# A change to a kernel

A Trainium2 kernel in Tile for eight cores. Each change is traced through the code before it is run; then its result is given, and at the end why.

## The inputs

From the reference program:

~~~python
kernel_name = 'mk_xattn_ffn_d1_seqx_r8_dc7007'
~~~

The reference program's inputs, by name, type and shape, before any split over the cores:

~~~text
x: bfloat16 [32, 64, 256]
ctx_2048: bfloat16 [32, 64, 256]
L0_xattn_Wq: bfloat16 [64, 64]
L0_xattn_bq: bfloat16 [64]
L0_xattn_Wk: bfloat16 [64, 64]
L0_xattn_bk: bfloat16 [64]
L0_xattn_Wv: bfloat16 [64, 64]
L0_xattn_bv: bfloat16 [64]
L0_xattn_Wo: bfloat16 [64, 64]
L0_xattn_bo: bfloat16 [64]
L0_ffn_w1: bfloat16 [704, 256]
L0_ffn_w2: bfloat16 [256, 704]
L0_ffn_w3: bfloat16 [704, 256]
~~~

## The kernel

This version passes the check below.

~~~python
import math
import ml_dtypes
import numpy as np
import concourse.bass as bass
import concourse.tile as tile
from concourse import mybir
from concourse.kernels.custom_comms.operand import DstId, remote_transfer
from concourse.libnrt import (
    TRN2_NUM_CORES_PER_NODE,
    PhysicalAddress,
    get_dma_mask_from_physical,
    logical_to_physical_core_id,
)
F32 = mybir.dt.float32
BF16 = mybir.dt.bfloat16
F16 = mybir.dt.float16
ALU = mybir.AluOpType
ACTF = mybir.ActivationFunctionType
AX = mybir.AxisListType
NH, KC, T, C = 8, 8, 256, 64
HID = 704
HS = HID // 8
EPS = 1e-5
def input_shard_spec():
    ax = ("core_a", "core_b", "hbm")
    return {
        "x": (ax, None, None),
        "ctx_2048": (ax, None, None),
        "L0_ffn_w1": (ax, None),
        "L0_ffn_w3": (ax, None),
        "L0_ffn_w2": (None, ax),
    }
def _consts():
    inv = 1.0 / (10000.0 ** (np.arange(0, KC, 2, dtype=np.float32) / KC))
    ang = np.arange(T, dtype=np.float32)[None, :] * inv[:, None]
    cos, sin = np.cos(ang), np.sin(ang)
    r = np.arange(128) % 32
    f = r % 4
    qt = np.where((r < 16)[:, None], cos[f], sin[f])
    kt = np.where(((r // 8) % 2 == 0)[:, None], cos[f], sin[f])
    tabs = np.concatenate([qt, kt], axis=1).astype(np.float16)
    sel = np.zeros((2, 64, 256), np.float32)
    for h in range(NH):
        for rr in range(32):
            col = h * 32 + rr
            j = rr % 8
            for which in range(2):
                plain = (rr < 16) if which == 0 else ((rr // 8) % 2 == 0)
                if plain:
                    sel[which, h * 8 + j, col] = 1.0
                elif j < 4:
                    sel[which, h * 8 + j + 4, col] = -1.0
                else:
                    sel[which, h * 8 + j - 4, col] = 1.0
    pack = np.zeros((128, 1024), np.uint16)
    pack[0:64, 0:256] = sel[0].astype(ml_dtypes.bfloat16).view(np.uint16)
    pack[64:128, 0:256] = sel[1].astype(ml_dtypes.bfloat16).view(np.uint16)
    pack[:, 256:768] = tabs.view(np.uint16)
    pack[:, 768:896] = np.eye(128, dtype=np.float32).astype(ml_dtypes.bfloat16).view(np.uint16)
    pack[:, 896:1024] = np.eye(128, dtype=np.float16).view(np.uint16)
    return pack.view(ml_dtypes.bfloat16)
def kernel(tc, ins, outs):
    nc = tc.nc
    out = outs[0]
    pack_d = nc.inline_tensor(_consts(), "const_pack")
    ET = mybir.EngineType
    with (
        tc.sbuf_pool(name="cst", bufs=1) as cst,
        tc.sbuf_pool(name="wk", bufs=2) as wk,
        tc.sbuf_pool(name="pp", bufs=6) as ppool,
        tc.psum_pool(name="ps", bufs=1) as ps,
        tc.psum_pool(name="pso", bufs=1) as pso,
        tc.psum_pool(name="pss", bufs=3) as pss,
    ):
        xs = cst.tile([128, 2, T], BF16, name="xs")
        cs = cst.tile([128, 2, T], BF16, name="cs")
        pack = cst.tile([128, 1024], BF16, name="pack")
        wqk = cst.tile([128, 64], BF16, name="wqk")
        wvo = cst.tile([64, 2, 64], BF16, name="wvo")
        bqk = cst.tile([128, 1], BF16, name="bqk")
        bvo = cst.tile([128, 2], BF16, name="bvo")
        w13 = cst.tile([HS, 2, 256], BF16, name="w13")
        w2s = cst.tile([128, 2, HS], BF16, name="w2s")
        wmine = cst.tile([128, 608], BF16, name="wmine")
        wall = cst.tile([128, 8, 608], BF16, name="wall")
        wsum = cst.tile([128, 4], F32, name="wsum")
        wsums = cst.tile([128, 8, 4], F32, name="wsums")
        every = [cst.tile([128, 8, T], BF16, name=f"every{p}") for p in range(2)]
        mine = [cst.tile([128, T], BF16, name=f"mine{p}") for p in range(2)]
        cc_ctx = tc.collective(
            replica_groups=[list(range(8))],
            shared_outs=[wsums[:], wall[:], every[0][:], every[1][:]],
            sems=4,
        )
        def col(n):
            return ins[f"L0_xattn_{n}"][:].rearrange("(a b) -> a b", b=1)
        sel = pack[:, 0:256]
        tabs = pack[:, 256:768].bitcast(F16).rearrange("q (a t) -> q a t", a=2)
        idb = pack[:, 768:896]
        idh = pack[:, 896:1024].bitcast(F16)
        mhalf = cst.tile([128, 1], F32, name="mhalf")
        ones = cst.tile([128, 128], F32, name="ones")
        scr = cst.tile([128, 1], F32, name="scr")
        wrm = cst.tile([128, 512], BF16, name="wrm")
        v9a = [cst.tile([128, 4, NH, 9], BF16, name=f"v9_{a}") for a in range(2)]
        v9 = [v9a[b % 2][:, (b // 2) * 2 : (b // 2) * 2 + 2] for b in range(4)]
        woT = cst.tile([128, 128], F16, name="woT")
        po5 = pso.tile([128, 512], F32, name="po5")
        poall = po5[:, 0:288].rearrange("q (a b h c) -> q a b h c", a=2, b=2, h=NH)
        wd = po5[:, 0:288]
        wqs = cst.tile([128, 256], F16, name="wqs")
        wks = cst.tile([128, 256], BF16, name="wks")
        wvT = cst.tile([128, 64], BF16, name="wvT")
        bias = cst.tile([128, 4], F32, name="bias")
        bo2 = cst.tile([128, 1], F32, name="bo2")
        wm = cst.tile([128, 3], F32, name="wm")
        wsc = cst.tile([128, 3], F32, name="wsc")
        xn = [cst.tile([128, T], F16, name=f"xn{p}") for p in range(2)]
        on = [cst.tile([128, 2, 128], F16, name=f"on{p}") for p in range(2)]
        rdall = cst.tile([128, 64], F32, name="rdall")
        flag = cst.tile([1, 1], mybir.dt.int32, name="flag")
        ksc = cst.tile([128, 4, 2, 2, T], F16, name="ksc")
        vsc = cst.tile([128, 4, 2, NH, 9], BF16, name="vsc")
        kcur = cst.tile([128, 2, 2, T], F16, name="kcur")
        vcur = cst.tile([128, 2, NH, 9], BF16, name="vcur")
        osc = cst.tile([128, 4, 16, 8], F16, name="osc")
        def loads():
            nc.sync.dma_start(out=xs[:], in_=ins["x"].rearrange("(p a) c t -> (a c) p t", a=2))
            nc.scalar.dma_start(out=pack[:, 0:768], in_=pack_d[:, 0:768])
            nc.sync.dma_start(out=wqk[0:64, :], in_=ins["L0_xattn_Wq"][:, :])
            nc.sync.dma_start(out=wqk[64:128, :], in_=ins["L0_xattn_Wk"][:, :])
            nc.sync.dma_start(out=bqk[0:64, :], in_=col("bq"))
            nc.sync.dma_start(out=cs[:], in_=ins["ctx_2048"].rearrange("(p a) c t -> (a c) p t", a=2))
            nc.sync.dma_start(out=pack[:, 768:1024], in_=pack_d[:, 768:1024])
            nc.sync.dma_start(out=w13[:, 0, :], in_=ins["L0_ffn_w1"][:, :])
            nc.sync.dma_start(out=w13[:, 1, :], in_=ins["L0_ffn_w3"][:, :])
            nc.sync.dma_start(out=w2s[:], in_=ins["L0_ffn_w2"].rearrange("(k q) h -> q k h", q=128))
            nc.sync.dma_start(out=wvo[:, 1, :], in_=ins["L0_xattn_Wo"][:, :])
            nc.gpsimd.dma_start(out=bqk[64:128, :], in_=col("bk"))
            nc.gpsimd.dma_start(out=wvo[:, 0, :], in_=ins["L0_xattn_Wv"][:, :])
        def loads2():
            for i, n in enumerate(("bv", "bo")):
                for d in range(2):
                    nc.gpsimd.dma_start(out=bvo[d * 64 : d * 64 + 64, i : i + 1], in_=col(n))
        def fills():
            nc.vector.memset(wrm[:], 0.0)
            nc.vector.memset(mhalf[:], -0.5)
            nc.scalar.activation(out=scr[:], in_=mhalf[:], func=ACTF.Exp)
            nc.vector.memset(ones[:], 1.0)
            nc.vector.memset(wsum[:], 0.0)
            for a in range(2):
                nc.vector.memset(v9a[a][:], 1.0)
            nc.vector.memset(wmine[:], 0.0)
            nc.vector.memset(woT[:], 0.0)
        def ln_stats(src, nm):
            st = wk.tile([128, 6], F32, name="st" + nm)
            mv = wk.tile([128, 2], F32, name="mv" + nm)
            nc.vector.bn_stats(out=st[:], in_=src)
            nc.vector.bn_aggr(out=mv[:], in_=st[:])
            return mv
        def ln1_a(p):
            mv = ln_stats(xs[:, p, :], "1")
            ve = wk.tile([128, 1], F32, name="ve1")
            rs = wk.tile([128, 1], F32, name="rs1")
            nc.vector.tensor_scalar(out=ve[:], in0=mv[:, 1:2], scalar1=EPS, scalar2=None, op0=ALU.add)
            nc.gpsimd.tensor_tensor(out=rs[:], in0=ve[:], in1=mhalf[:], op=ALU.pow)
            return mv, rs
        def ln1_b(p, mv, rs, eng):
            eng.tensor_scalar(out=xn[p][:], in0=xs[:, p, :], scalar1=mv[:, 0:1], scalar2=rs[:], op0=ALU.subtract, op1=ALU.mult)
        def warm(n, dst=None):
            for _ in range(n):
                nc.tensor.matmul(wd if dst is None else dst, lhsT=wrm[:, 0:128], rhs=wrm[:, 0:288], start=True, stop=True)
        def prep_w(which, pq):
            w = slice(which * 64, which * 64 + 64)
            for d in range(2):
                nc.tensor.matmul(pq[d * 64 : d * 64 + 64, 0, 0:256], lhsT=wqk[w, :], rhs=sel[w, :], start=True, stop=True)
            nc.scalar.activation(out=(wks if which else wqs)[:], in_=pq[:, 0, 0:256], func=ACTF.Copy)
        def prep_b_mm(which, pq):
            w = slice(which * 64, which * 64 + 64)
            for j in range(2):
                nc.tensor.matmul(pq[:, 1, j : 1 + j], lhsT=sel[w, j * 128 : j * 128 + 128], rhs=bqk[w, :], start=True, stop=True)
        def prep_b(which, pq):
            nc.vector.tensor_copy(out=bias[:, which * 2 : which * 2 + 2], in_=pq[:, 1, 0:2])
        def prep_v():
            pwv = ps.tile([128, 64], F32, name="pwv", tag="m")
            for d in range(2):
                nc.tensor.matmul(pwv[d * 64 : d * 64 + 64, :], lhsT=wvo[:, 0, :], rhs=idb[0:64, 0:64], start=True, stop=True)
            nc.scalar.activation(out=wvT[:], in_=pwv[:], func=ACTF.Copy)
        strips = [[[cst.tile([128, 2, T], F16, name=f"st{p}{w}{j}") for j in range(2)] for w in range(2)] for p in range(2)]
        def rope_mm(dst, b, which, j):
            p, a = b // 2, b % 2
            s = slice(a * 64, a * 64 + 64)
            src = cs[s, p, :] if which else xn[p][s, :]
            nc.tensor.matmul(dst, lhsT=(wks if which else wqs)[s, j * 128 : j * 128 + 128], rhs=src, start=True, stop=True)
        def rope_fin(src, b, which, j):
            nc.vector.scalar_tensor_tensor(
                out=strips[b // 2][which][j][:, b % 2], in0=src, scalar=bias[:, which * 2 + j : which * 2 + j + 1],
                in1=tabs[:, which, :], op0=ALU.add, op1=ALU.mult,
            )
        pj = {}
        def rope_m(b, j):
            pj[b, j] = ps.tile([128, 2, T], F32, name="pj", tag="m")
            for which in (1, 0):
                rope_mm(pj[b, j][:, which, :], b, which, j)
        def rope_f(b, j):
            for which in (1, 0):
                rope_fin(pj[b, j][:, which, :], b, which, j)
        def rope(b, j):
            rope_m(b, j)
            rope_f(b, j)
        def vproj(a, pv):
            s = slice(a * 64, a * 64 + 64)
            for p in range(2):
                for st in range(2):
                    nc.tensor.matmul(pv[:, p * 2 + st, :], lhsT=cs[s, p, st * 128 : st * 128 + 128], rhs=wvT[s, :], start=True, stop=True)
            nc.vector.tensor_copy(
                out=v9a[a][:, :, :, 0:8], in_=pv.rearrange("q k (h c) -> q k h c", c=8),
            )
        pS, pe = {}, {}
        def scores(d):
            b, j = d // 2, d % 2
            for e in (2 * d, 2 * d + 1):
                pS[e] = pss.tile([128, 2, 2, T], F32, name="pS", tag="s")
            for st in range(2):
                for hl in range(4):
                    r = slice(hl * 32, hl * 32 + 32)
                    nc.tensor.matmul(
                        pS[2 * d + hl // 2][:, hl % 2, st, :], lhsT=strips[b // 2][1][j][r, b % 2, st * 128 : st * 128 + 128],
                        rhs=strips[b // 2][0][j][r, b % 2, :], start=True, stop=True, tile_position=(hl * 32, 0),
                    )
        def expo(e):
            pe[e] = ppool.tile([128, 2, 2, T], BF16, name="pe")
            nc.scalar.activation(out=pe[e][:], in_=pS[e][:], func=ACTF.Exp, scale=1.0 / math.sqrt(KC))
        def pv_mm(e):
            b, hp = e // 4, e % 4
            for hh in range(2):
                h = hp * 2 + hh
                for tt in range(2):
                    for st in range(2):
                        nc.tensor.matmul(
                            poall[:, b % 2, tt, h, :], lhsT=pe[e][:, hh, st, tt * 128 : tt * 128 + 128],
                            rhs=v9[b][:, st, h, :], start=st == 0, stop=st == 1,
                        )
        def normalise(b):
            p, a = b // 2, b % 2
            po = poall[:, a]
            rd = rdall[:, b * 16 : b * 16 + 16]
            nc.vector.reciprocal(out=rd, in_=po.rearrange("q a h c -> q (a h) c")[:, :, 8])
            for tt in range(2):
                nc.vector.tensor_tensor(
                    out=on[p][:, tt, a * 64 : a * 64 + 64].rearrange("q (h c) -> q h c", c=8),
                    in0=po[:, tt, :, 0:8],
                    in1=rd[:, tt * 8 : tt * 8 + 8].unsqueeze(2).broadcast_to([128, 8, 8]), op=ALU.mult,
                )
        def absmax(dst, src):
            nc.vector.tensor_reduce(out=dst, in_=src, axis=AX.X, op=ALU.max, apply_absolute_value=True)
        class Ffn:
            def __init__(f, p, aux):
                f.p, f.aux = p, aux
                def t(n, w, dt=F32, np_=128):
                    return cst.tile([np_, w], dt, name=f"{n}_{p}")
                f.oT = t("oT", T, F16)
                f.x1, f.xc, f.xq = t("x1", T), t("xc", T), t("xq", T, F16)
                f.sx, f.ss, f.ve, f.rs, f.am, f.ac, f.ra = (t(n, 1) for n in ("sx", "ss", "ve", "rs", "am", "ac", "ra"))
                f.c0, f.c1, f.rc, f.ec, f.t0, f.t1, f.rh, f.c2 = (t(n, 1) for n in ("c0", "c1", "rc", "ec", "t0", "t1", "rh", "c2"))
                f.sq = t("sq", T, BF16)
                f.xqT = cst.tile([128, 2, 128], BF16, name=f"xqT_{p}")
                f.g, f.mg = t("g", HID), t("mg", 2)
                f.th = [t(f"th{ch}", 352) for ch in range(2)]
                f.hq = t("hq", HID, F16)
                f.hqT = cst.tile([HS, 8, 128], BF16, name=f"hqT_{p}")
                f.p13, f.pth = {}, {}
            def o_tr(f, pool, tag, pt=None):
                f.pt = pool.tile([128, 2, 128], F16, name="ptO", tag=tag)[:] if pt is None else pt
                for tt in range(2):
                    nc.tensor.transpose(f.pt[:, tt, :], on[f.p][:, tt, :], idh)
            def o_evac(f, act):
                src = f.pt.rearrange("q a b -> q (a b)")
                if act:
                    nc.scalar.activation(out=f.oT[:], in_=src, func=ACTF.Copy)
                else:
                    nc.vector.tensor_copy(out=f.oT[:], in_=src)
            def proj(f, pool, tag, px=None):
                f.px = pool.tile([128, T], F32, name="px", tag=tag)[:] if px is None else px
                nc.tensor.matmul(f.px, lhsT=woT[:], rhs=f.oT[:], start=True, stop=True)
            def norm_a(f, fill=()):
                fill = iter(fill)
                step = lambda: next(fill, lambda: None)()
                nc.vector.scalar_tensor_tensor(out=f.x1[:], in0=f.px, scalar=bo2[:], in1=xs[:, f.p, :], op0=ALU.add, op1=ALU.add, accum_out=f.sx[:])
                step()
                nc.vector.tensor_scalar(out=f.xc[:], in0=f.x1[:], scalar1=float(T), scalar2=f.sx[:], op0=ALU.mult, op1=ALU.subtract)
                step()
                absmax(f.am[:], f.xc[:])
                step()
            def quant(f):
                nc.vector.tensor_scalar(out=f.xq[:], in0=f.xc[:], scalar1=f.ra[:], scalar2=1536.0, op0=ALU.mult, op1=ALU.add)
            def norm_b(f, part=False, fill=()):
                fill = iter(fill)
                step = lambda: next(fill, lambda: None)()
                nc.vector.tensor_scalar(
                    out=f.ac[:], in0=f.am[:], scalar1=1.0 / 127.0, scalar2=T * EPS * math.sqrt(EPS) / 127.0, op0=ALU.mult, op1=ALU.max
                )
                step()
                nc.vector.reciprocal(out=f.ra[:], in_=f.ac[:])
                step()
                if not part:
                    f.quant()
            def var(f):
                nc.scalar.activation(out=f.sq[:], in_=f.xc[:], func=ACTF.Square, accum_out=f.ss[:])
            def norm_c(f):
                g = nc.gpsimd
                g.tensor_scalar(out=f.ve[:], in0=f.ss[:], scalar1=1.0 / T, scalar2=EPS * T * T, op0=ALU.mult, op1=ALU.add)
                g.tensor_tensor(out=f.rs[:], in0=f.ve[:], in1=mhalf[:], op=ALU.pow)
                g.tensor_scalar(out=f.c0[:], in0=f.ac[:], scalar1=f.rs[:], scalar2=wm[:, 0:1], op0=ALU.mult, op1=ALU.mult)
                g.tensor_scalar(out=f.c1[:], in0=f.ac[:], scalar1=f.rs[:], scalar2=wm[:, 1:2], op0=ALU.mult, op1=ALU.mult)
                g.tensor_scalar(out=f.rc[:], in0=f.ve[:], scalar1=f.rs[:], scalar2=f.ra[:], op0=ALU.mult, op1=ALU.mult)
                g.tensor_scalar(out=f.ec[:], in0=f.rc[:], scalar1=wsc[:, 1:2], scalar2=EPS / 127.0, op0=ALU.mult, op1=ALU.mult)
            def x_tr(f, pool, tag, ptx=None):
                f.ptx = pool.tile([128, 2, 128], F16, name="ptx", tag=tag)[:] if ptx is None else ptx
                for dk in range(2):
                    nc.tensor.transpose(f.ptx[:, dk, :], f.xq[:, dk * 128 : dk * 128 + 128], idh)
            def x_evac(f, act=False):
                if act:
                    nc.scalar.activation(out=f.xqT[:], in_=f.ptx, func=ACTF.Copy, bias=-1536.0)
                    return
                nc.vector.tensor_scalar(out=f.xqT[:], in0=f.ptx, scalar1=-1536.0, scalar2=None, op0=ALU.add)
            def mm1(f, ch, which, own=False):
                if ch not in f.p13:
                    two = None if own else pss.tile([128, 2, 512], F32, name=f"p13_{ch}", tag="s")
                    f.p13[ch] = [ps.tile([128, 512], F32, name="p13m", tag="m")[:] if own else two[:, 0], None if own else two[:, 1]]
                if f.p13[ch][which] is None:
                    f.p13[ch][which] = pss.tile([128, 512], F32, name="p13u", tag="s")[:]
                for dk in range(2):
                    o = which * 176 + dk * 88
                    nc.tensor.matmul(
                        f.p13[ch][which][:, 0:352], lhsT=f.xqT[:, dk, :], rhs=wall[:, ch * 4 : ch * 4 + 4, o : o + 88],
                        start=dk == 0, stop=dk == 1,
                    )
            def silu(f, ch):
                nc.scalar.activation(out=f.th[ch][:], in_=f.p13[ch][0][:, 0:352], func=ACTF.Silu, scale=f.c0[:])
            def gate(f, ch):
                nc.vector.tensor_tensor(out=f.g[:, ch * 352 : ch * 352 + 352], in0=f.th[ch][:], in1=f.p13[ch][1][:, 0:352], op=ALU.mult)
            def gmax(f, ch):
                absmax(f.mg[:, ch : ch + 1], f.g[:, ch * 352 : ch * 352 + 352])
            def scale_a(f):
                nc.vector.tensor_scalar(out=f.t0[:], in0=f.mg[:, 0:1], scalar1=1.0 / 127.0, scalar2=f.ec[:], op0=ALU.mult, op1=ALU.max)
            def scale_b(f):
                nc.vector.tensor_scalar(out=f.t1[:], in0=f.mg[:, 1:2], scalar1=1.0 / 127.0, scalar2=f.t0[:], op0=ALU.mult, op1=ALU.max)
                nc.vector.reciprocal(out=f.rh[:], in_=f.t1[:])
            def hquant(f, ch, act):
                o = slice(ch * 352, ch * 352 + 352)
                if act:
                    nc.scalar.activation(out=f.hq[:, o], in_=f.g[:, o], func=ACTF.Copy, scale=f.rh[:], bias=1536.0)
                else:
                    nc.vector.tensor_scalar(out=f.hq[:, o], in0=f.g[:, o], scalar1=f.rh[:], scalar2=1536.0, op0=ALU.mult, op1=ALU.add)
            def c2s(f):
                nc.gpsimd.tensor_tensor(out=f.t0[:], in0=f.t1[:], in1=f.c1[:], op=ALU.mult)
                nc.gpsimd.tensor_tensor(out=f.c2[:], in0=f.t0[:], in1=wm[:, 2:3], op=ALU.mult)
            def h_tr(f, ch, pool, tag):
                f.pth[ch] = pool.tile([HS, 4, 128], F16, name="pth", tag=tag)
                for k in range(4):
                    kk = ch * 4 + k
                    nc.tensor.transpose(f.pth[ch][:, k, :], f.hq[:, kk * HS : kk * HS + HS], idh)
            def h_evac(f, ch, act):
                dst = f.hqT[:, ch * 4 : ch * 4 + 4, :]
                if act:
                    nc.scalar.activation(out=dst, in_=f.pth[ch][:], func=ACTF.Copy, bias=-1536.0)
                else:
                    nc.vector.tensor_scalar(out=dst, in0=f.pth[ch][:], scalar1=-1536.0, scalar2=None, op0=ALU.add)
            def mm2(f, ch, alt=False):
                if ch == 0:
                    f.py = pss.tile([128, T], F32, name="py", tag="s") if alt else ps.tile([128, T], F32, name="py", tag="m")
                for k in range(ch * 4, ch * 4 + 4):
                    nc.tensor.matmul(f.py[:], lhsT=f.hqT[:, k, :], rhs=wall[0:HS, k, 352:608], start=k == 0, stop=k == 7)
            def out(f):
                nc.vector.scalar_tensor_tensor(out=mine[f.p][:], in0=f.py[:], scalar=f.c2[:], in1=f.x1[:], op0=ALU.mult, op1=ALU.add)
        def wsum_local(cc):
            junk = wk.tile([128, 256], BF16, name="junk")
            for i in range(2):
                nc.scalar.activation(out=junk[0:HS, :], in_=w13[:, i, :], func=ACTF.Abs, accum_out=wsum[0:HS, i : i + 1])
            nc.vector.tensor_reduce(out=wsum[:, 2:3], in_=w2s[:].rearrange("q a b -> q (a b)"), axis=AX.X, op=ALU.add, apply_absolute_value=True)
            inc = cc.remote_dma_broadcast_einops(wsums[:], wsum[:], remote_sem=cc.sems[0], repeat="R p f -> S p R f")
            cc.wait_inc(cc.sems[0], inc, acquire=[wsums[:]])
        def wquant(cc):
            pw = po5[:, 288:512]
            nc.tensor.matmul(pw[:, 0:32], lhsT=ones[:], rhs=wsums[:].rearrange("q r f -> q (r f)"), start=True, stop=True)
            wt = wk.tile([128, 3], F32, name="wt")
            for d in range(2):
                nc.tensor.matmul(pw[d * 64 : d * 64 + 64, 64:128], lhsT=wvo[:, 1, :], rhs=idb[0:64, 0:64], start=True, stop=True)
            nc.vector.tensor_reduce(out=wt[:], in_=pw[:, 0:32].rearrange("q (r f) -> q f r", f=4)[:, 0:3, :], axis=AX.X, op=ALU.add)
            nc.vector.tensor_scalar(out=wm[:], in0=wt[:], scalar1=1.0 / (HID * 256), scalar2=EPS, op0=ALU.mult, op1=ALU.max)
            nc.vector.reciprocal(out=wsc[:], in_=wm[:])
            for d in range(2):
                s = slice(d * 64, d * 64 + 64)
                nc.vector.tensor_copy(out=woT[s, s], in_=pw[s, 64:128])
            yield
            for i in range(2):
                nc.gpsimd.tensor_scalar(out=w13[:, i, :], in0=w13[:, i, :], scalar1=wsc[0:HS, i : i + 1], scalar2=192.0, op0=ALU.mult, op1=ALU.add)
            f2 = w2s[:].rearrange("q a b -> q (a b)")
            nc.gpsimd.tensor_scalar(out=f2, in0=f2, scalar1=wsc[:, 2:3], scalar2=192.0, op0=ALU.mult, op1=ALU.add)
            yield
            nc.tensor.matmul(pw[:, 0:1], lhsT=woT[:], rhs=bvo[:, 0:1], start=True, stop=True)
            nc.vector.tensor_tensor(out=bo2[:], in0=pw[:, 0:1], in1=bvo[:, 1:2], op=ALU.add)
            f13 = w13[:].rearrange("q a b -> q (a b)")
            nc.vector.tensor_scalar(out=f13, in0=f13, scalar1=193.0, scalar2=191.0, op0=ALU.min, op1=ALU.max)
            nc.vector.tensor_scalar(out=f2, in0=f2, scalar1=193.0, scalar2=191.0, op0=ALU.min, op1=ALU.max)
            yield
            ptf = ps.tile([128, 512], F32, name="ptw", tag="m")
            pt = ptf[:].bitcast(BF16)
            for i in range(2):
                for dk in range(2):
                    o = i * 176 + dk * 88
                    nc.tensor.transpose(pt[:, o : o + 88], w13[:, i, dk * 128 : dk * 128 + 128], idb[0:HS, 0:HS])
            for dk in range(2):
                nc.tensor.transpose(pt[0:HS, 352 + dk * 128 : 352 + dk * 128 + 128], w2s[:, dk, :], idb)
            nc.vector.tensor_scalar(out=wmine[:, 0:352], in0=pt[:, 0:352], scalar1=-192.0, scalar2=None, op0=ALU.add)
            nc.vector.tensor_scalar(out=wmine[0:HS, 352:608], in0=pt[0:HS, 352:608], scalar1=-192.0, scalar2=None, op0=ALU.add)
            inc = cc.remote_dma_broadcast_einops(wall[:], wmine[:], remote_sem=cc.sems[1], repeat="R p f -> S p R f")
            cc.wait_inc(cc.sems[1], inc, acquire=[wall[:]])
            yield
        def guard():
            cl = wk.tile([128, 64], F32, name="cl")
            cnt = wk.tile([128, 1], F32, name="cnt")
            nc.gpsimd.tensor_scalar(out=cl[:], in0=rdall[:], scalar1=1e20, scalar2=1e-20, op0=ALU.min, op1=ALU.max)
            yield
            nc.vector.scalar_tensor_tensor(out=cl[:], in0=cl[:], scalar=1.0, in1=rdall[:], op0=ALU.mult, op1=ALU.is_equal, accum_out=cnt[:])
            yield
            nc.tensor.matmul(poall[0:1, 0, 0, 0, 0:1], lhsT=ones[:, 0:1], rhs=cnt[:], start=True, stop=True)
            yield
            nc.vector.tensor_scalar(out=flag[:], in0=poall[0:1, 0, 0, 0, 0:1], scalar1=-1.0, scalar2=8192.0, op0=ALU.mult, op1=ALU.add)
            yield
        def redo(f0, f1):
            sc = 1.0 / math.sqrt(KC)
            rsc = pss.tile([128, 2, 512], F32, name="rsc", tag="s")
            for b in range(4):
                for w in range(2):
                    for j in range(2):
                        nc.gpsimd.tensor_copy(out=ksc[:, b, w, j, :], in_=strips[b // 2][w][j][:, b % 2, :])
                nc.gpsimd.tensor_copy(out=vsc[:, b], in_=v9[b])
            with tc.For_i(0, 4, 1) as b:
                bs = bass.ds(b, 1)
                nc.vector.tensor_copy(out=kcur[:], in_=ksc[:, bs].squeeze(1))
                nc.vector.tensor_copy(out=vcur[:], in_=vsc[:, bs].squeeze(1))
                for h in range(NH):
                    j, r = h // 4, slice((h % 4) * 32, (h % 4) * 32 + 32)
                    for tt in range(2):
                        pS2 = rsc[:, 0, 0:T]
                        mx = wk.tile([128, 1], F32, name="mx")
                        nm = wk.tile([128, 1], F32, name="nm")
                        pr = wk.tile([128, T], BF16, name="pr")
                        prT = wk.tile([128, 2, 128], BF16, name="prT")
                        nc.tensor.matmul(
                            pS2, lhsT=kcur[r, 0, j, tt * 128 : tt * 128 + 128], rhs=kcur[r, 1, j, :],
                            start=True, stop=True, tile_position=((h % 4) * 32, 0),
                        )
                        nc.vector.tensor_reduce(out=mx[:], in_=pS2, axis=AX.X, op=ALU.max)
                        nc.vector.tensor_scalar(out=nm[:], in0=mx[:], scalar1=-sc, scalar2=None, op0=ALU.mult)
                        nc.scalar.activation(out=pr[:], in_=pS2, func=ACTF.Exp, scale=sc, bias=nm[:])
                        pt2 = rsc[:, 1, 0:128].bitcast(BF16).rearrange("q (a b) -> q a b", a=2)
                        for st in range(2):
                            nc.tensor.transpose(pt2[:, st, :], pr[:, st * 128 : st * 128 + 128], idb)
                        nc.vector.tensor_copy(out=prT[:], in_=pt2)
                        for st in range(2):
                            nc.tensor.matmul(poall[:, 0, tt, h, :], lhsT=prT[:, st, :], rhs=vcur[:, st, h, :], start=st == 0, stop=st == 1)
                rd = wk.tile([128, 16], F32, name="rd")
                nc.vector.reciprocal(out=rd[:], in_=poall[:, 0].rearrange("q a h c -> q (a h) c")[:, :, 8])
                nc.vector.tensor_tensor(
                    out=osc[:, bs].squeeze(1), in0=poall[:, 0].rearrange("q a h c -> q (a h) c")[:, :, 0:8],
                    in1=rd[:].unsqueeze(2).broadcast_to([128, 16, 8]), op=ALU.mult,
                )
            for b in range(4):
                for tt in range(2):
                    nc.vector.tensor_copy(
                        out=on[b // 2][:, tt, (b % 2) * 64 : (b % 2) * 64 + 64].rearrange("q (h c) -> q h c", c=8), in_=osc[:, b, tt * 8 : tt * 8 + 8, :]
                    )
            for f in (f0, f1):
                f.o_tr(None, None, rsc[:, 0, 0:128].bitcast(F16).rearrange("q (a b) -> q a b", a=2))
                f.o_evac(False)
                f.proj(None, None, rsc[:, 1, 0:T])
                f.norm_a()
                f.norm_b()
                f.var()
                f.norm_c()
                f.x_tr(None, None, f1.ptx if f is f1 else rsc[:, 0, 0:128].bitcast(F16).rearrange("q (a b) -> q a b", a=2))
                if f is f0:
                    f.x_evac()
                    for ch in range(2):
                        f.mm1(ch, 0)
                        f.mm1(ch, 1)
                    f.silu(0)
                    f.silu(1)
                    f.gate(0)
                    f.gmax(0)
        def arms():
            for arm in tc.SwitchCoreId([ET.Pool], n=4 * TRN2_NUM_CORES_PER_NODE):
                yield arm, arm.logical % 8
        def gather(cc, p):
            dst = out.rearrange("(r p a) c t -> p (a c) r t", p=2, a=2)
            for arm, rank in arms():
                chip = [
                    logical_to_physical_core_id(
                        (arm.logical - rank + r) % TRN2_NUM_CORES_PER_NODE, arm.node_id_4 & 1, trn_type="TRN2"
                    )
                    for r in range(8)
                ]
                masks = [get_dma_mask_from_physical(c, chip[0]) for c in chip]
                if rank == 0:
                    cc.wait_entry_barrier(synchronizes=[])
                    cc.wait_inc(cc.sems[2 + p], sum(bin(m).count("1") for m in masks[1:]), acquire=[every[p][:]])
                    continue
                pa = PhysicalAddress.from_phys(chip[0])
                cc.remote_dma_fused(
                    [
                        remote_transfer(
                            dst_ids=[DstId(rid=pa.rid, pnc=pa.pnc)], dma_engine_mask=masks[rank],
                            remote_sem=cc.sems[2 + p].sem, src=mine[p][:], dst=every[p][:, rank, :],
                        )
                    ]
                )
            with tc.If(rank_sp == 0):
                nc.sync.dma_start(out=dst[p][:, 0, :], in_=mine[p][:])
                nc.sync.dma_start(out=dst[p][:, 1:8, :], in_=every[p][:, 1:8, :])
        with cc_ctx as cc, tc.manual_schedule(engines={ET.PE, ET.Activation, ET.DVE, ET.Pool, ET.SP}):
            loads()
            rank_sp = nc.sync.partition_id()
            fills()
            warm(12)
            pq = [pss.tile([128, 2, 512], F32, name=f"pq{i}", tag="s") for i in range(2)]
            st0 = ln1_a(0)
            prep_w(0, pq[0])
            prep_w(1, pq[1])
            ln1_b(0, *st0, nc.vector)
            st1 = ln1_a(1)
            loads2()
            warm(1)
            p0 = ps.tile([128, T], F32, name="p0", tag="m")
            rope_mm(p0[:], 0, 0, 0)
            prep_b_mm(0, pq[0])
            prep_b(0, pq[0])
            prep_b_mm(1, pq[1])
            rope_mm(wd[:, 0:256], 0, 1, 0)
            rope_fin(p0[:], 0, 0, 0)
            prep_b(1, pq[1])
            rope_fin(wd[:, 0:256], 0, 1, 0)
            rc = pss.tile([128, 2, 2, T], F32, name="rc", tag="s")
            rope_mm(rc[:, 0, 0], 0, 1, 1)
            rope_mm(rc[:, 1, 0], 1, 1, 0)
            rope_mm(rc[:, 0, 1], 0, 0, 1)
            rope_mm(rc[:, 1, 1], 1, 0, 0)
            prep_v()
            scores(0)
            rope_fin(rc[:, 0, 0], 0, 1, 1)
            rope_fin(rc[:, 0, 1], 0, 0, 1)
            ln1_b(1, *st1, nc.gpsimd)
            rope_fin(rc[:, 1, 0], 1, 1, 0)
            rope_fin(rc[:, 1, 1], 1, 0, 0)
            wsum_local(cc)
            vproj(0, wd[:, 0:256].rearrange("q (k c) -> q k c", c=64))
            vproj(1, ps.tile([128, 4, 64], F32, name="pv", tag="m")[:])
            expo(0)
            expo(1)
            wq = wquant(cc)
            f0 = Ffn(0, nc.vector)
            f1 = Ffn(1, nc.vector)
            R = lambda *a: (lambda: rope(*a))
            WQ = lambda: next(wq)
            N = lambda b: (lambda: normalise(b))
            P = lambda e: (lambda: pv_mm(e))
            Rm = lambda *a: (lambda: rope_m(*a))
            Rf = lambda *a: (lambda: rope_f(*a))
            L = lambda f, *a: (lambda: f(*a))
            side = [
                [P(0), R(1, 1)],
                [P(1), R(2, 0), P(2)],
                [P(3), N(0), R(2, 1), P(4)],
                [P(5), P(6), WQ, R(3, 0), WQ],
                [P(7), N(1), R(3, 1), P(8), WQ],
                [P(9), P(10), WQ],
                [L(f0.o_tr, ps, "m"), P(11), L(f0.o_evac, False), L(f0.proj, ps, "m"), N(2), f0.norm_a, P(12)],
                [P(13), L(f0.norm_b, True), P(14)],
            ]
            for d in range(8):
                if d < 7:
                    scores(d + 1)
                    expo(2 * d + 2)
                    expo(2 * d + 3)
                for f in side[d]:
                    f()
            pv_mm(15)
            f0.var()
            f0.norm_c()
            nc.scalar.activation(out=scr[:], in_=mhalf[:], func=ACTF.Silu)
            warm(6, ps.tile([128, 288], F32, name="wtile", tag="m")[:])
            normalise(3)
            f0.quant()
            f1.o_tr(ps, "m")
            f0.x_tr(pss, "s")
            f1.o_evac(False)
            f1.proj(ps, "m")
            f0.x_evac()
            G = guard()
            gs = lambda: next(G)
            gs()
            f0.mm1(0, 0)
            f0.mm1(0, 1)
            f0.silu(0)
            f1.norm_a([gs, gs])
            f0.mm1(1, 0)
            f0.mm1(1, 1)
            f1.var()
            f0.silu(1)
            f1.norm_b(False, [gs])
            f1.norm_c()
            f1.x_tr(ps, "m")
            f0.gate(0)
            f0.gmax(0)
            uns = nc.values_load(flag[0:1, 0:1], skip_runtime_bounds_check_because="only compared with zero")
            with tc.If(uns != 0):
                redo(f0, f1)
            f1.x_evac(True)
            f0.gate(1)
            f1.mm1(0, 0, "m")
            f1.silu(0)
            f1.mm1(0, 1)
            f1.mm1(1, 0)
            f1.mm1(1, 1)
            f1.silu(1)
            f0.gmax(1)
            f0.scale_a()
            f0.scale_b()
            f0.c2s()
            f0.hquant(0, True)
            f0.h_tr(0, ps, "m")
            f1.gate(0)
            f0.hquant(1, True)
            f0.h_tr(1, pss, "s")
            warm(5)
            f1.gmax(0)
            f1.gate(1)
            f1.scale_a()
            f0.h_evac(0, True)
            f0.h_evac(1, True)
            f1.gmax(1)
            f1.scale_b()
            f0.mm2(0)
            f0.mm2(1)
            f1.hquant(0, False)
            f1.hquant(1, True)
            f1.c2s()
            f1.h_tr(0, pss, "s")
            f1.h_tr(1, pss, "s")
            f0.out()
            gather(cc, 0)
            f1.h_evac(0, False)
            f1.h_evac(1, True)
            f1.mm2(0, True)
            f1.mm2(1)
            f1.out()
            gather(cc, 1)
~~~

## The check

Each version is built for the chip and then run in the instruction-level simulator with its race detector on. The run must end, and the outputs must be finite and agree with the reference within bounds. A version can fail by a data race, a semaphore race, a deadlock, NaN or inf, wrong values, a read of memory that it has not written, or a refusal by the build. The simulator fills memory that was never written with NaN and refuses most reads of bytes that still belong to an earlier tile. Tile gives a tile its slot at its first write; tiles of one tag take their slots in the order in which the code first writes them, while other ready work may be reordered; a deadlock over slots is found when the kernel is built.

## Change 1, to the kernel above

~~~diff
--- before.py
+++ after.py
@@ -241,12 +241,14 @@
                             poall[:, b % 2, tt, h, :], lhsT=pe[e][:, hh, st, tt * 128 : tt * 128 + 128],
                             rhs=v9[b][:, st, h, :], start=st == 0, stop=st == 1,
                         )
-        def normalise(b):
+        def normalise(b, fill=()):
+            fill = iter(fill)
             p, a = b // 2, b % 2
             po = poall[:, a]
             rd = rdall[:, b * 16 : b * 16 + 16]
             nc.vector.reciprocal(out=rd, in_=po.rearrange("q a h c -> q (a h) c")[:, :, 8])
             for tt in range(2):
+                next(fill, lambda: None)()
                 nc.vector.tensor_tensor(
                     out=on[p][:, tt, a * 64 : a * 64 + 64].rearrange("q (h c) -> q h c", c=8),
                     in0=po[:, tt, :, 0:8],
@@ -346,6 +348,7 @@
                 nc.vector.tensor_scalar(out=f.t0[:], in0=f.mg[:, 0:1], scalar1=1.0 / 127.0, scalar2=f.ec[:], op0=ALU.mult, op1=ALU.max)
             def scale_b(f):
                 nc.vector.tensor_scalar(out=f.t1[:], in0=f.mg[:, 1:2], scalar1=1.0 / 127.0, scalar2=f.t0[:], op0=ALU.mult, op1=ALU.max)
+            def scale_c(f):
                 nc.vector.reciprocal(out=f.rh[:], in_=f.t1[:])
             def hquant(f, ch, act):
                 o = slice(ch * 352, ch * 352 + 352)
@@ -356,19 +359,19 @@
             def c2s(f):
                 nc.gpsimd.tensor_tensor(out=f.t0[:], in0=f.t1[:], in1=f.c1[:], op=ALU.mult)
                 nc.gpsimd.tensor_tensor(out=f.c2[:], in0=f.t0[:], in1=wm[:, 2:3], op=ALU.mult)
-            def h_tr(f, ch, pool, tag):
-                f.pth[ch] = pool.tile([HS, 4, 128], F16, name="pth", tag=tag)
+            def h_tr(f, ch, pool, tag, dst=None):
+                f.pth[ch] = pool.tile([HS, 4, 128], F16, name="pth", tag=tag)[:] if dst is None else dst
                 for k in range(4):
                     kk = ch * 4 + k
                     nc.tensor.transpose(f.pth[ch][:, k, :], f.hq[:, kk * HS : kk * HS + HS], idh)
             def h_evac(f, ch, act):
                 dst = f.hqT[:, ch * 4 : ch * 4 + 4, :]
                 if act:
-                    nc.scalar.activation(out=dst, in_=f.pth[ch][:], func=ACTF.Copy, bias=-1536.0)
+                    nc.scalar.activation(out=dst, in_=f.pth[ch], func=ACTF.Copy, bias=-1536.0)
                 else:
-                    nc.vector.tensor_scalar(out=dst, in0=f.pth[ch][:], scalar1=-1536.0, scalar2=None, op0=ALU.add)
-            def mm2(f, ch, alt=False):
-                if ch == 0:
+                    nc.vector.tensor_scalar(out=dst, in0=f.pth[ch], scalar1=-1536.0, scalar2=None, op0=ALU.add)
+            def mm2(f, ch, alt=False, keep=False):
+                if ch == 0 and not keep:
                     f.py = pss.tile([128, T], F32, name="py", tag="s") if alt else ps.tile([128, T], F32, name="py", tag="m")
                 for k in range(ch * 4, ch * 4 + 4):
                     nc.tensor.matmul(f.py[:], lhsT=f.hqT[:, k, :], rhs=wall[0:HS, k, 352:608], start=k == 0, stop=k == 7)
@@ -473,24 +476,36 @@
                     nc.vector.tensor_copy(
                         out=on[b // 2][:, tt, (b % 2) * 64 : (b % 2) * 64 + 64].rearrange("q (h c) -> q h c", c=8), in_=osc[:, b, tt * 8 : tt * 8 + 8, :]
                     )
+            r0, r1 = rsc[:, 0], rsc[:, 1]
+            tr = r0[:, 0:128].bitcast(F16).rearrange("q (a b) -> q a b", a=2)
             for f in (f0, f1):
-                f.o_tr(None, None, rsc[:, 0, 0:128].bitcast(F16).rearrange("q (a b) -> q a b", a=2))
+                f.o_tr(None, None, tr)
                 f.o_evac(False)
-                f.proj(None, None, rsc[:, 1, 0:T])
+                f.proj(None, None, r1[:, 0:T])
                 f.norm_a()
                 f.norm_b()
                 f.var()
                 f.norm_c()
-                f.x_tr(None, None, f1.ptx if f is f1 else rsc[:, 0, 0:128].bitcast(F16).rearrange("q (a b) -> q a b", a=2))
+                f.x_tr(None, None, tr)
+                f.x_evac()
+                f.p13 = {ch: [r0, r1] for ch in range(2)}
+                for ch in range(2):
+                    f.mm1(ch, 0)
+                    f.mm1(ch, 1)
+                    f.silu(ch)
+                    f.gate(ch)
+                    f.gmax(ch)
+                f.scale_a()
+                f.scale_b()
+                f.scale_c()
+                f.c2s()
+                for ch in range(2):
+                    f.hquant(ch, False)
                 if f is f0:
-                    f.x_evac()
                     for ch in range(2):
-                        f.mm1(ch, 0)
-                        f.mm1(ch, 1)
-                    f.silu(0)
-                    f.silu(1)
-                    f.gate(0)
-                    f.gmax(0)
+                        f.h_tr(ch, None, None, r0[0:HS, 0:256].bitcast(F16).rearrange("q (a b) -> q a b", a=4))
+                        f.h_evac(ch, False)
+                        f.mm2(ch, keep=True)
         def arms():
             for arm in tc.SwitchCoreId([ET.Pool], n=4 * TRN2_NUM_CORES_PER_NODE):
                 yield arm, arm.logical % 8
@@ -577,7 +592,7 @@
                 [P(7), N(1), R(3, 1), P(8), WQ],
                 [P(9), P(10), WQ],
                 [L(f0.o_tr, ps, "m"), P(11), L(f0.o_evac, False), L(f0.proj, ps, "m"), N(2), f0.norm_a, P(12)],
-                [P(13), L(f0.norm_b, True), P(14)],
+                [P(13), P(14)],
             ]
             for d in range(8):
                 if d < 7:
@@ -590,8 +605,7 @@
             f0.var()
             f0.norm_c()
             nc.scalar.activation(out=scr[:], in_=mhalf[:], func=ACTF.Silu)
-            warm(6, ps.tile([128, 288], F32, name="wtile", tag="m")[:])
-            normalise(3)
+            normalise(3, [lambda: f0.norm_b(True)])
             f0.quant()
             f1.o_tr(ps, "m")
             f0.x_tr(pss, "s")
@@ -606,32 +620,32 @@
             f0.silu(0)
             f1.norm_a([gs, gs])
             f0.mm1(1, 0)
+            f1.var()
+            f1.norm_b(False, [gs])
+            f1.x_tr(ps, "m")
             f0.mm1(1, 1)
-            f1.var()
+            f1.norm_c()
             f0.silu(1)
-            f1.norm_b(False, [gs])
-            f1.norm_c()
-            f1.x_tr(ps, "m")
             f0.gate(0)
+            f1.x_evac()
             f0.gmax(0)
-            uns = nc.values_load(flag[0:1, 0:1], skip_runtime_bounds_check_because="only compared with zero")
-            with tc.If(uns != 0):
-                redo(f0, f1)
-            f1.x_evac(True)
-            f0.gate(1)
+            warm(3)
             f1.mm1(0, 0, "m")
             f1.silu(0)
+            f0.gate(1)
+            f0.scale_a()
+            f0.gmax(1)
             f1.mm1(0, 1)
             f1.mm1(1, 0)
             f1.mm1(1, 1)
-            f1.silu(1)
-            f0.gmax(1)
-            f0.scale_a()
+            warm(3)
             f0.scale_b()
+            f1.gate(0)
+            f0.scale_c()
             f0.c2s()
             f0.hquant(0, True)
+            f1.silu(1)
             f0.h_tr(0, ps, "m")
-            f1.gate(0)
             f0.hquant(1, True)
             f0.h_tr(1, pss, "s")
             warm(5)
@@ -642,17 +656,21 @@
             f0.h_evac(1, True)
             f1.gmax(1)
             f1.scale_b()
+            f1.scale_c()
             f0.mm2(0)
             f0.mm2(1)
             f1.hquant(0, False)
             f1.hquant(1, True)
             f1.c2s()
+            uns = nc.values_load(flag[0:1, 0:1], skip_runtime_bounds_check_because="only compared with zero")
+            with tc.If(uns != 0):
+                redo(f0, f1)
             f1.h_tr(0, pss, "s")
             f1.h_tr(1, pss, "s")
+            f1.h_evac(0, False)
+            f1.h_evac(1, True)
             f0.out()
             gather(cc, 0)
-            f1.h_evac(0, False)
-            f1.h_evac(1, True)
             f1.mm2(0, True)
             f1.mm2(1)
             f1.out()
~~~

### Trace

1. The diff, hunk by hunk.
 - `normalise` gains `fill`, run once before each of its two multiplies (reads `poall`, writes `rdall`, `on[p]`).
 - `scale_b` loses its reciprocal into `f.rh`, now in `scale_c`.
 - `h_tr` takes `dst`, `h_evac` uses `f.pth[ch]` as an access pattern, and `mm2` gains `keep`, which reuses `f.py`.
 - `redo` runs the whole FFN for both objects in `rsc` (tag "s", two banks), up to `hquant`, and for f0 through `mm2(keep=True)`.
 - `side[7]` loses `L(f0.norm_b, True)`.
 - The `wtile` warm (tag "m") goes, and `normalise(3, [lambda: f0.norm_b(True)])` takes over `f0.norm_b`.
 - The tail is reordered: `f1.x_tr`, `f1.norm_c`, `f1.x_evac`, `f0.gate(1)` and `f1.silu(1)` move, among others, and two `warm(3)` are added.
 - The `If` with `redo` moves below `f1.c2s()`. `f1.h_evac` moves above `f0.out()`.

2. `normalise` fill. With one entry, tt=0 calls `f0.norm_b(True)` and tt=1 gets the no-op. DVE order becomes reciprocal(rd), `f0.ac`, `f0.ra`, multiply tt=0, multiply tt=1. `norm_b` reads `f0.am`, written by `absmax(f.am[:], f.xc[:])` in `side[6]`. The input exists, and `f0.quant()` follows on the same engine with `f0.ra` behind it. That use is in order.

3. `h_tr`/`h_evac`. Without `dst`, `f.pth[ch]` is `tile[:]` of shape [88,4,128]. With it, `r0[0:HS, 0:256].bitcast(F16)` is 512 halves per partition, viewed as 4 x 128. The shapes agree, and the output dtype matches the F16 input of the transpose.

4. `scale_c`. Who writes `rh` before each `hquant`? For f0, `f0.scale_c()` precedes `f0.hquant(0, True)`. For f1, `f1.scale_c()` follows `f1.scale_b()` and precedes `f1.hquant(0, False)`. In `redo`, `f.scale_c()` precedes `f.hquant(ch, False)`. No `rh` is missing.

5. Which other operations need the outputs of the moved `f0.norm_b`? The code after the loop is, in order:
 - `pv_mm(15)`
 - `f0.var()`
 - `f0.norm_c()`
 - the Silu table activation
 - `normalise(3, [lambda: f0.norm_b(True)])`

 `norm_c` is on GpSimd: `g.tensor_scalar(out=f.c0[:], in0=f.ac[:], scalar1=f.rs[:], ...)`, the same for `f.c1`, and `f.rc` takes `scalar2=f.ra[:]`. So `f0.ac` and `f0.ra` are read by instructions that the code emits before the ones that write them.

6. Could an earlier write supply those bytes? `f.ac` and `f.ra` come from `t(n, 1)`, each its own `cst.tile` with name `ac_0` or `ra_0`. `fills()` touches only `wrm`, `mhalf`, `scr`, `ones`, `wsum`, `v9a`, `wmine` and `woT`. `norm_a` writes `x1`, `sx`, `xc` and `am`. `var` writes `sq` and `ss`. The only writer of `ac` and `ra` is `norm_b`, and for f0 its sole earlier call was the removed one in `side[7]`. `redo` also calls `norm_b`, but later, and only if `uns != 0`.

7. Could scheduling put the write first? A dependency is drawn from accesses in the order traced. A read traced first gives no read-after-write edge; at best the later write must wait for the read. The Pool order is also fixed by `manual_schedule`. So on every schedule c0, c1 and rc take an `ac`/`ra` that has no writer behind it. A tile gets its slot at its first write, so at the read `ac_0` does not even hold a slot of its own. In simulation such bytes are NaN or refused.

8. Would the value matter? `f0.c0` scales `silu`, `f0.rc` feeds `ec` and then `t0`, and `f0.c1` feeds `c2` and `f0.out()`. Nothing recomputes them outside `redo`, so the wrong read is live.

9. f1's version of the same order: `f1.var()`, `f1.norm_b(False, [gs])`, `f1.x_tr`, `f0.mm1(1, 1)`, `f1.norm_c()`. Here `ac` and `ra` are written before `norm_c`. This contrast confirms that the f0 ordering alone is at fault.

10. Tag "m" (one slot) in the tail: f0 px, f1 ptO, f1 px, f1 ptx, p13m, pth, py. f1 px is read in `f1.norm_a` before `x_tr`; ptx by `f1.x_evac()` before `f1.mm1(0, 0, "m")`; p13m by `f1.silu(0)` before `f0.h_tr(0, ps, "m")`; pth by `f0.h_evac(0, True)` before `f0.mm2(0)`. `f0.py` lives to `f0.out()` with no later "m" tile. No slot cycle.

11. Tag "s" (three slots): f0 ptx, p13_0, p13_1, then f1's p13u, p13_1, f0's pth(1), then rsc, two pth, py. p13u can take ptx's slot after `f0.x_evac()`. f1's p13_1 can take that of p13_0 after `f0.gate(0)`. pth(1) can take f0's p13_1 slot, whose readers `f0.silu(1)` and `f0.gate(1)` come earlier. rsc is written after `f1.gate(1)`. No tile waits on a later reader.

12. `redo` in its new place. It rebinds `f.p13`, but no `mm1`, `silu` or `gate` follows it. `f0.mm2(ch, keep=True)` rewrites `f0.py`, allocated by `f0.mm2(0)` above, and `f0.out()` reads it afterwards. For f1 it ends at `hq`, and `f1.h_tr` comes next. The guard's `flag` is written in `f1.norm_b`'s fill, before `values_load`. These are consistent.

13. The added `warm(3)` calls write `po5[:, 0:288]` after guard's last read of `poall`. The accesses share one tile, so the PSUM bank stays ordered: PE after the DVE read, and `redo` restarts each group with `start`.

14. Weighing. Slots, `redo` and the split functions close. The certain fault, met on every schedule and before the reordered tail, is `f0.norm_c()` reading `f0.ac` and `f0.ra` ahead of their only writer. The forecast is a read of never-written memory, caught at the read itself rather than as a later NaN output.

Verdict before the run: it reads memory that it has not written, or goes out of bounds (chance of passing: 2 in 100).

### Result

The version read memory that it had not written, or went out of bounds.

~~~text
concourse.bass_interp.WorkerFailure: Worker process crashed during simulation: 2 (exit code 1), 3 (exit code 1), 4 (exit code 1), 5 (exit code 1), 6 (exit code 1), 7 (exit code 1), 8 (exit code 1)
Worker 2 raised RuntimeError: Attempt to read data for sbuf tensor ac_0_299 (id: 76) accessed memory that's uninitialized
(The other workers' errors are in this exception's `raised`, and on stderr.)
~~~

## Trying a fix

Steps 5 to 7 found it: `ac_0_299` is `f0.ac`, which `f0.norm_c()` reads before the moved `f0.norm_b(True)` writes it; `f0.ra` has the same slip. Moving `f0.norm_c()` below `normalise(3, ...)` supplies both values and keeps the new fill. The f1 and `redo` orders already hold.

~~~diff
--- before.py
+++ after.py
@@ -604,7 +604,7 @@
             pv_mm(15)
             f0.var()
-            f0.norm_c()
             nc.scalar.activation(out=scr[:], in_=mhalf[:], func=ACTF.Silu)
             normalise(3, [lambda: f0.norm_b(True)])
+            f0.norm_c()
             f0.quant()
             f1.o_tr(ps, "m")
~~~

With the patch, `f0.ac` and `f0.ra` are written on DVE before Pool reads them, and `f0.ss` still comes from `f0.var()`. Pool then runs `norm_c` before the first guard step, and neither waits on later code. No tile or slot is added. The remaining risk is a fault hidden behind the crash, in the reordered tail or in the longer `redo`; slot order there traces cleanly, so a pass is likely. Chance of passing: 88 in 100.

The patched version passed the check.

The pass confirms that no producer is missing any more on the simulated path; the patched version was not run on a chip. The patch cures the fault, since Pool now reads values that DVE has written, and `norm_b` stays in the new fill. It gives up only the early issue of `norm_c`, whose first two instructions need neither value. By the traced order, `f0.norm_c` as the second entry of the fill would also come after `f0.norm_b(True)`; that version was not run.

## Why change 1 failed

Tile draws dependencies from the traced order, so a read traced ahead of the tile's sole writer has no producer, whatever the engines. This rests on the code order and the message. Before the change, `L(f0.norm_b, True)` in `side[7]` was traced ahead of `f0.norm_c()` and supplied both operands.

The results on a chip would be unreliable too (not run). Pool would read leftover SBUF bytes for `ac` and `ra`. These enter `c0`, `c1` and `rc`, and from there the f0 Silu scale, `ec` and `c2`. No later line recomputes them unless `redo` runs.

The trace in hindsight. The forecast before the first run was right. Step 5 decided it, and step 6 found the only writer. Two remarks rest on less than the code. Step 7's "does not even hold a slot of its own" was an inference from the rule that a slot comes at the first write; the message names a tensor and reports only that its memory is uninitialized. Step 7 also left open "NaN or refused"; the result settles it as refused. The pass of the patched version supports steps 10 to 13 in the build and the simulator only: slot order, the new place of the `If` with `redo` and the added `warm(3)` calls raised nothing there. Nothing printed shows that the branch was taken, so the pass does not by itself test the values that `redo` computes.

To carry over. When a call that writes small per-object tiles is moved behind other work, list every reader of each tile it writes, on other engines too, and check that each is traced after the new place of the call.
